# Earlier small-table lookups across group boundaries, a reordered turn list and a paired staging buffer in the W1 split

A Trainium2 kernel in raw Bass, reviewed for correctness before it was run.

## The reference

~~~python
import numpy as np
import jax
import jax.numpy as jnp
def _softmax(x, axis=-1):
    return jax.nn.softmax(x, axis=axis)
def _gelu(x):
    return jax.nn.gelu(x, approximate=True)
def _silu(x):
    return jax.nn.silu(x)
def _sigmoid(x):
    return jax.nn.sigmoid(x)
def _layernorm(x, axis=-1, eps=1e-05):
    m = jnp.mean(x, axis=axis, keepdims=True)
    v = jnp.var(x, axis=axis, keepdims=True)
    return (x - m) / jnp.sqrt(v + eps)
def _scatter_add(tgt, idx, src, axis=0):
    return tgt.at[idx].add(src)
def _segment_sum(src, seg, n):
    return jax.ops.segment_sum(src, seg, n)
kernel_name = 'mk_dlrm_tower_d1_rec_r8_24401c'
def setup_inputs(seed: int=0):
    np.random.seed(seed)
    _w = jnp.asarray
    def _rec_inputs():
        import jax
        import jax.numpy as jnp
        _tk = jax.random.key(seed)
        dense_ctx = jax.random.normal(jax.random.fold_in(_tk, 190), (2048, 16), jnp.float32)
        ids = jnp.stack([jax.random.randint(jax.random.fold_in(_tk, 200 + f), (2048,), 0, v, jnp.int32) for f, v in enumerate([1250, 1000, 1250, 1250, 1250, 1250, 125000, 12500, 1000, 1250, 12500, 1250, 1000, 1250, 12500, 12500, 12500, 1000, 1000, 1250, 1000, 1250, 1000, 1250, 1000, 1250, 1250])], axis=1)
        tbl_0 = 0.05 * jax.random.normal(jax.random.fold_in(_tk, 500 + 0), (1250, 128), jnp.float32)
        tbl_1 = 0.05 * jax.random.normal(jax.random.fold_in(_tk, 500 + 1), (1000, 128), jnp.float32)
        tbl_2 = 0.05 * jax.random.normal(jax.random.fold_in(_tk, 500 + 2), (1250, 128), jnp.float32)
        tbl_3 = 0.05 * jax.random.normal(jax.random.fold_in(_tk, 500 + 3), (1250, 128), jnp.float32)
        tbl_4 = 0.05 * jax.random.normal(jax.random.fold_in(_tk, 500 + 4), (1250, 128), jnp.float32)
        tbl_5 = 0.05 * jax.random.normal(jax.random.fold_in(_tk, 500 + 5), (1250, 128), jnp.float32)
        tbl_6 = 0.05 * jax.random.normal(jax.random.fold_in(_tk, 500 + 6), (125000, 128), jnp.float32)
        tbl_7 = 0.05 * jax.random.normal(jax.random.fold_in(_tk, 500 + 7), (12500, 128), jnp.float32)
        tbl_8 = 0.05 * jax.random.normal(jax.random.fold_in(_tk, 500 + 8), (1000, 128), jnp.float32)
        tbl_9 = 0.05 * jax.random.normal(jax.random.fold_in(_tk, 500 + 9), (1250, 128), jnp.float32)
        tbl_10 = 0.05 * jax.random.normal(jax.random.fold_in(_tk, 500 + 10), (12500, 128), jnp.float32)
        tbl_11 = 0.05 * jax.random.normal(jax.random.fold_in(_tk, 500 + 11), (1250, 128), jnp.float32)
        tbl_12 = 0.05 * jax.random.normal(jax.random.fold_in(_tk, 500 + 12), (1000, 128), jnp.float32)
        tbl_13 = 0.05 * jax.random.normal(jax.random.fold_in(_tk, 500 + 13), (1250, 128), jnp.float32)
        tbl_14 = 0.05 * jax.random.normal(jax.random.fold_in(_tk, 500 + 14), (12500, 128), jnp.float32)
        tbl_15 = 0.05 * jax.random.normal(jax.random.fold_in(_tk, 500 + 15), (12500, 128), jnp.float32)
        tbl_16 = 0.05 * jax.random.normal(jax.random.fold_in(_tk, 500 + 16), (12500, 128), jnp.float32)
        tbl_17 = 0.05 * jax.random.normal(jax.random.fold_in(_tk, 500 + 17), (1000, 128), jnp.float32)
        tbl_18 = 0.05 * jax.random.normal(jax.random.fold_in(_tk, 500 + 18), (1000, 128), jnp.float32)
        tbl_19 = 0.05 * jax.random.normal(jax.random.fold_in(_tk, 500 + 19), (1250, 128), jnp.float32)
        tbl_20 = 0.05 * jax.random.normal(jax.random.fold_in(_tk, 500 + 20), (1000, 128), jnp.float32)
        tbl_21 = 0.05 * jax.random.normal(jax.random.fold_in(_tk, 500 + 21), (1250, 128), jnp.float32)
        tbl_22 = 0.05 * jax.random.normal(jax.random.fold_in(_tk, 500 + 22), (1000, 128), jnp.float32)
        tbl_23 = 0.05 * jax.random.normal(jax.random.fold_in(_tk, 500 + 23), (1250, 128), jnp.float32)
        tbl_24 = 0.05 * jax.random.normal(jax.random.fold_in(_tk, 500 + 24), (1000, 128), jnp.float32)
        tbl_25 = 0.05 * jax.random.normal(jax.random.fold_in(_tk, 500 + 25), (1250, 128), jnp.float32)
        tbl_26 = 0.05 * jax.random.normal(jax.random.fold_in(_tk, 500 + 26), (1250, 128), jnp.float32)
        _rk = jax.random.fold_in(_tk, 7)
        W_top1 = 0.0521996 * jax.random.normal(jax.random.fold_in(_tk, 801), (367, 512), jnp.float32)
        W_top2 = 0.0441942 * jax.random.normal(jax.random.fold_in(_tk, 802), (512, 256), jnp.float32)
        W_top3 = 0.0625 * jax.random.normal(jax.random.fold_in(_tk, 803), (256, 1), jnp.float32)
        b_top1 = jnp.zeros((512,), jnp.float32)
        b_top2 = jnp.zeros((256,), jnp.float32)
        return (dense_ctx, ids, tbl_0, tbl_1, tbl_2, tbl_3, tbl_4, tbl_5, tbl_6, tbl_7, tbl_8, tbl_9, tbl_10, tbl_11, tbl_12, tbl_13, tbl_14, tbl_15, tbl_16, tbl_17, tbl_18, tbl_19, tbl_20, tbl_21, tbl_22, tbl_23, tbl_24, tbl_25, tbl_26, W_top1, b_top1, W_top2, b_top2, W_top3)
    dense_ctx, ids, tbl_0, tbl_1, tbl_2, tbl_3, tbl_4, tbl_5, tbl_6, tbl_7, tbl_8, tbl_9, tbl_10, tbl_11, tbl_12, tbl_13, tbl_14, tbl_15, tbl_16, tbl_17, tbl_18, tbl_19, tbl_20, tbl_21, tbl_22, tbl_23, tbl_24, tbl_25, tbl_26, W_top1, b_top1, W_top2, b_top2, W_top3 = _rec_inputs()
    def _L0_rec_setup():
        import jax, jax.numpy as jnp
        import numpy as np
        NUM_FEATURES = 27
        EMBED_DIM = 128
        BATCH = 4096
        key = jax.random.key(seed)
        inputs = jax.random.normal(key, (BATCH, NUM_FEATURES, EMBED_DIM), dtype=jnp.float32)
        return {'inputs': inputs}
    _L0_rec_all = _L0_rec_setup()
    _L0_rec_in = {k: v for k, v in _L0_rec_all.items() if k in ()}
    del _L0_rec_all
    return {'dense_ctx': dense_ctx, 'ids': ids, 'tbl_0': tbl_0, 'tbl_1': tbl_1, 'tbl_2': tbl_2, 'tbl_3': tbl_3, 'tbl_4': tbl_4, 'tbl_5': tbl_5, 'tbl_6': tbl_6, 'tbl_7': tbl_7, 'tbl_8': tbl_8, 'tbl_9': tbl_9, 'tbl_10': tbl_10, 'tbl_11': tbl_11, 'tbl_12': tbl_12, 'tbl_13': tbl_13, 'tbl_14': tbl_14, 'tbl_15': tbl_15, 'tbl_16': tbl_16, 'tbl_17': tbl_17, 'tbl_18': tbl_18, 'tbl_19': tbl_19, 'tbl_20': tbl_20, 'tbl_21': tbl_21, 'tbl_22': tbl_22, 'tbl_23': tbl_23, 'tbl_24': tbl_24, 'tbl_25': tbl_25, 'tbl_26': tbl_26, 'W_top1': W_top1, 'b_top1': b_top1, 'W_top2': W_top2, 'b_top2': b_top2, 'W_top3': W_top3}
def reference(dense_ctx, ids, tbl_0, tbl_1, tbl_2, tbl_3, tbl_4, tbl_5, tbl_6, tbl_7, tbl_8, tbl_9, tbl_10, tbl_11, tbl_12, tbl_13, tbl_14, tbl_15, tbl_16, tbl_17, tbl_18, tbl_19, tbl_20, tbl_21, tbl_22, tbl_23, tbl_24, tbl_25, tbl_26, W_top1, b_top1, W_top2, b_top2, W_top3):
    import jax
    import jax.numpy as jnp
    def _L0_rec_ref(inputs):
        import jax, jax.numpy as jnp
        import numpy as np
        NUM_FEATURES = 27
        EMBED_DIM = 128
        BATCH = 4096
        interactions = jnp.einsum('bnd,bmd->bnm', inputs, inputs)
        n = inputs.shape[1]
        i, j = jnp.triu_indices(n, k=1)
        return interactions[:, i, j]
    e = jnp.stack([tbl_0[ids[:, 0]], tbl_1[ids[:, 1]], tbl_2[ids[:, 2]], tbl_3[ids[:, 3]], tbl_4[ids[:, 4]], tbl_5[ids[:, 5]], tbl_6[ids[:, 6]], tbl_7[ids[:, 7]], tbl_8[ids[:, 8]], tbl_9[ids[:, 9]], tbl_10[ids[:, 10]], tbl_11[ids[:, 11]], tbl_12[ids[:, 12]], tbl_13[ids[:, 13]], tbl_14[ids[:, 14]], tbl_15[ids[:, 15]], tbl_16[ids[:, 16]], tbl_17[ids[:, 17]], tbl_18[ids[:, 18]], tbl_19[ids[:, 19]], tbl_20[ids[:, 20]], tbl_21[ids[:, 21]], tbl_22[ids[:, 22]], tbl_23[ids[:, 23]], tbl_24[ids[:, 24]], tbl_25[ids[:, 25]], tbl_26[ids[:, 26]]], axis=1)
    z = _L0_rec_ref(e)
    z = z.reshape(z.shape[0], -1)
    h = jnp.concatenate([z, dense_ctx], axis=1)
    h = jnp.maximum(h @ W_top1 + b_top1, 0.0)
    h = jnp.maximum(h @ W_top2 + b_top2, 0.0)
    y = h @ W_top3
    return y
_drawn_inputs = setup_inputs
def setup_inputs(seed=0):
    import zlib
    import numpy as np
    out = dict(_drawn_inputs(seed))
    spreads = {'b_top1': (0.0, 0.1), 'b_top2': (0.0, 0.1)}
    factors = {}
    for name, (base, spread) in spreads.items():
        noise = np.random.default_rng([zlib.crc32(name.encode()), seed]).standard_normal(out[name].shape)
        drawn = base * np.exp(spread * noise) if base else spread * noise
        out[name] = jnp.asarray(drawn.astype(out[name].dtype))
    for name, factor in factors.items():
        out[name] = (out[name] * factor).astype(out[name].dtype)
    return out
~~~

## The kernel before

This version passed the check below.

~~~python
from contextlib import ExitStack
import numpy as np
import concourse.bass as bass
from concourse import mybir
P = 128
FEATURES = 27
DIM = 128
BATCH = 2048
CTX = 16
HID1, HID2 = 512, 256
TILES = BATCH // P
GROUP = 2
GROUPS = TILES // GROUP
PAIRS = (GROUPS - 2) // 2
WIDE = GROUP * P
QUAD = 32
QUADS = P // QUAD
SLOT = 7
UNIT_SETS = 8
UNIT = UNIT_SETS * QUADS
UNITS = WIDE // UNIT
SMALL_ROWS = 1000
CHUNKS = 8
ROWS_P = SMALL_ROWS // CHUNKS
SMALL = 8
LARGE = FEATURES - SMALL
TURNS = (LARGE + 3) // 4
GROUP_TURNS = SMALL // 2 + GROUP * TURNS
PER_BANK = GROUP_TURNS // 2
CTX_AT = P - QUAD
def turn_slots(k):
    return min(4, LARGE - 4 * k)
ORDER = [("tile", 0, 0)]
for i in range(SMALL // 2):
    ORDER += [("tile", 0, i + 1), ("small", 2 * i)]
ORDER += [("tile", 1, k) for k in range(TURNS)]
def small_turn(k):
    return ORDER.index(("small", k - k % 2))
def tile_turn(s, k):
    return ORDER.index(("tile", s, k))
def tower(nc, ids, ids_small, large_tables, small_tables, ctx_t, w1_upper, w1_lower, b1, w2, b2, w3, out):
    fp32, fp32r, int32 = mybir.dt.float32, mybir.dt.float32r, mybir.dt.int32
    ACT = mybir.ActivationFunctionType
    ALU = mybir.AluOpType
    with ExitStack() as stack:
        def sb(name, shape, dt=fp32):
            return stack.enter_context(nc.sbuf_tensor(name, shape, dt))
        def sem(name):
            return stack.enter_context(nc.semaphore(name))
        ids_sb = sb("ids_sb", [P, TILES * LARGE], int32)
        ids_now = sb("ids_now", [P, GROUP, LARGE], int32)
        rows = sb("rows", [P, GROUP, LARGE, DIM])
        side = sb("side", [P, BATCH])
        ids_row = sb("ids_row", [SMALL, WIDE], fp32r)
        picks = sb("picks", [SMALL, SMALL, P], fp32r)
        row_no = sb("row_no", [P, CHUNKS])
        raw = sb("raw", [P, 2, 2, HID1])
        row_int = sb("row_int", [P, CHUNKS], int32)
        table_h = sb("table_h", [P, SMALL, CHUNKS, DIM], fp32r)
        table_l = sb("table_l", [P, SMALL, CHUNKS, DIM], fp32r)
        onehot = sb("onehot", [P, 2, CHUNKS, WIDE], fp32r)
        emb = sb("emb", [P, WIDE, QUAD])
        inter_h = sb("inter_h", [P, 2, SLOT, WIDE], fp32r)
        inter_l = sb("inter_l", [P, 2, SLOT, WIDE], fp32r)
        hid1 = sb("hid1", [P, HID1 // P, WIDE])
        hid2 = sb("hid2", [P, HID2 // P, WIDE])
        raw_table = emb[:, :, :].rearrange("p b f -> p (b f)").rearrange("p (n c) -> p n c", n=SMALL)
        w2_sb = sb("w2_sb", [P, HID1 // P, HID2])
        raw_w1 = [raw[:, 0], raw[:, 1]] + [
            a[:, :, :].rearrange("p a b -> p (a b)").rearrange("p (h n) -> p h n", h=2) for a in (hid1, w2_sb)]
        low_h = inter_h[:, 1, 0:HID1 // WIDE, :].rearrange("p m b -> p (m b)")
        low_raw = hid2[:, :, :].rearrange("p c b -> p (c b)")
        w1_sb = sb("w1_sb", [P, SLOT, HID1], fp32r)
        w3_sb = sb("w3_sb", [P, HID2 // P])
        b1_sb = sb("b1_sb", [P, HID1 // P])
        b2_sb = sb("b2_sb", [P, HID2 // P])
        ident = sb("ident", [P, P])
        y_sb = sb("y_sb", [P, TILES])
        ps_t = [stack.enter_context(nc.psum_tensor(f"ps_t{i}", [P, 4 * P], fp32)) for i in range(2)]
        ps_g = [stack.enter_context(nc.psum_tensor(f"ps_g{i}", [P, UNIT_SETS, P], fp32)) for i in range(2)]
        ps_h = stack.enter_context(nc.psum_tensor("ps_h", [P, 2, WIDE], fp32))
        ps_i = stack.enter_context(nc.psum_tensor("ps_i", [P, 2, WIDE], fp32))
        ids_in = sem("ids_in")
        ids_staged = sem("ids_staged")
        pool_passed = sem("pool_passed")
        ids_small_in = sem("ids_small_in")
        ctx_in = sem("ctx_in")
        weights_in = sem("weights_in")
        table_in = [sem(f"table_in_{n}") for n in range(SMALL)]
        table_high = sem("table_high")
        table_split = sem("table_split")
        w1_in = [sem(f"w1_in_{j}") for j in range(SLOT)]
        w1_high = sem("w1_high")
        w1_split = sem("w1_split")
        const_zero = sem("const_zero")
        const_made = sem("const_made")
        pads_zero = sem("pads_zero")
        picks_made = sem("picks_made")
        row_no_made = sem("row_no_made")
        low_made = sem("low_made")
        ids_row_ready = sem("ids_row_ready")
        ids_spread = sem("ids_spread")
        onehot_ready = [sem(f"onehot_ready_{i}") for i in range(2)]
        onehot_used = [sem(f"onehot_used_{i}") for i in range(2)]
        rows_in = [[sem(f"rows_in_{s}_{k}") for k in range(TURNS)] for s in range(GROUP)]
        transposed = sem("transposed")
        turn_out = [sem(f"turn_out_{i}") for i in range(2)]
        unit_done = sem("unit_done")
        unit_high = sem("unit_high")
        unit_low = sem("unit_low")
        layer1_done = sem("layer1_done")
        layer1_out = sem("layer1_out")
        layer2_done = sem("layer2_done")
        layer2_out = sem("layer2_out")
        layer3_done = sem("layer3_done")
        layer3_out = sem("layer3_out")
        out_stored = sem("out_stored")
        def block_aps(u, j, q, inter):
            n = min(SLOT, FEATURES - q * SLOT)
            to = inter[QUAD * q:QUAD * (q + 1), 0:n, u * UNIT:(u + 1) * UNIT]
            of = ps_g[u % 2][QUAD * j:QUAD * (j + 1), :, j * FEATURES + q * SLOT:j * FEATURES + q * SLOT + n]
            return to.rearrange("p m (c b) -> p b c m", b=QUADS)[:, j], of
        block = stack.enter_context(nc.Block())
        @block.sync
        def _(sp):
            sp.dma_start(ids_sb[:, :], ids).then_inc(ids_in, 16)
            sp.dma_start(side[0:SMALL, :].bitcast(int32), ids_small).then_inc(ids_small_in, 16)
            for n in range(SMALL):
                sp.dma_start(raw_table[0:ROWS_P, n, :], small_tables[n].rearrange("(p c) d -> p (c d)", c=CHUNKS)
                             ).then_inc(table_in[n], 16)
            sp.wait_ge(picks_made, 1)
            for j in range(SLOT):
                if j >= len(raw_w1):
                    sp.wait_ge(w1_split, j + 1 - len(raw_w1))
                sp.dma_start(raw_w1[j % len(raw_w1)][:, 0, :], w1_upper[:, j, :]).then_inc(w1_in[j], 16)
                sp.dma_start(raw_w1[j % len(raw_w1)][:, 1, :], w1_lower[:, j, :]).then_inc(w1_in[j], 16)
            for copy in range(2):
                sp.dma_start(side[CTX_AT + copy * CTX:CTX_AT + (copy + 1) * CTX, :], ctx_t).then_inc(ctx_in, 16)
            sp.wait_ge(w1_split, SLOT)
            sp.dma_start(w2_sb[:, :, :], w2).then_inc(weights_in, 16)
            sp.dma_start(b1_sb[:, :], b1).then_inc(weights_in, 16)
            sp.dma_start(b2_sb[:, :], b2).then_inc(weights_in, 16)
            sp.dma_start(w3_sb[:, :], w3).then_inc(weights_in, 16)
            sp.wait_ge(layer3_out, GROUPS + 1)
            sp.dma_start(out, y_sb[:, :]).then_inc(out_stored, 16)
            sp.wait_ge(out_stored, 16)
        @block.gpsimd
        def _(pool):
            def gather_tile(indices, s):
                for i in range(LARGE):
                    nc.gpsimd.indirect_dma_start(
                        rows[:, s, i, :], None, large_tables[i],
                        bass.IndirectOffsetOnAxis(ap=indices[:, i:i + 1], axis=0),
                    ).then_inc(rows_in[s][i // 4], 16)
            nc.gpsimd.memset(ident[:, :], 0.0).then_inc(const_zero, 1)
            nc.gpsimd.memset(hid1[0:SMALL, :, :], 0.0).then_inc(const_zero, 1)
            pool.wait_ge(const_zero, 2)
            nc.gpsimd.affine_select(out=ident[:, :], in_=ident[:, :], compare_op=ALU.not_equal, fill=1.0,
                                    base=0, pattern=[[-1, P]], channel_multiplier=1).then_inc(const_made, 1)
            block_of = hid1[0:SMALL, :, :].rearrange("p c d -> p (c d)").rearrange("p (k d) -> p k d", k=SMALL)
            nc.gpsimd.affine_select(out=block_of, in_=block_of, compare_op=ALU.not_equal, fill=1.0,
                                    base=0, pattern=[[-1, SMALL], [0, P]], channel_multiplier=1).then_inc(const_made, 1)
            nc.gpsimd.iota(row_int[:, :], pattern=[[1, CHUNKS]], base=0,
                           channel_multiplier=CHUNKS).then_inc(const_made, 1)
            pool.wait_ge(ids_in, 16)
            for s in range(GROUP):
                gather_tile(ids_sb[:, s * LARGE:(s + 1) * LARGE], s)
            with pool.Fori(1, GROUPS) as g:
                for s in range(GROUP):
                    pool.wait_ge(transposed, (g - 1) * (GROUP * TURNS) + (s + 1) * TURNS)
                    pool.sem_inc(pool_passed, 1)
                    nc.gpsimd.tensor_copy(ids_now[:, s, :], ids_sb[:, bass.ds(g * (GROUP * LARGE) + s * LARGE, LARGE)]
                                          ).then_inc(ids_staged, 1)
                    pool.wait_ge(ids_staged, (g - 1) * GROUP + (s + 1))
                    pool.sem_inc(pool_passed, 1)
                    gather_tile(ids_now[:, s, :], s)
        @block.tensor
        def _(pe):
            def spread_ids(k, g):
                for i in range(2):
                    last = nc.tensor.matmul(ps_i[:, i, :], picks[:, k + i, :], ids_row[:, :], start=True, stop=True)
                last.then_inc(ids_spread, 1)
            def look_up_small(k, g):
                turn = small_turn(k)
                pe.wait_ge(onehot_ready[k % 2], g * (SMALL // 2) + (k // 2 + 1))
                if k % 2 == 1 and k + 1 < SMALL:
                    spread_ids(k + 1, g)
                if k % 2 == 0:
                    pe.wait_ge(turn_out[turn % 2], g * PER_BANK + (turn // 2 + 1))
                to = ps_t[turn % 2][:, (k % 2) * WIDE:(k % 2 + 1) * WIDE]
                for c in range(CHUNKS):
                    for part in (table_h, table_l):
                        last = nc.tensor.matmul(to, part[0:ROWS_P, k, c, :], onehot[0:ROWS_P, k % 2, c, :],
                                                start=(c == 0 and part is table_h),
                                                stop=(c == CHUNKS - 1 and part is table_l))
                last.then_inc(onehot_used[k % 2], 1)
            def transpose(s, k, g):
                turn = tile_turn(s, k)
                pe.wait_ge(rows_in[s][k], (g + 1) * (16 * turn_slots(k)))
                pe.wait_ge(turn_out[turn % 2], g * PER_BANK + (turn // 2 + 1))
                for i in range(turn_slots(k)):
                    last = nc.tensor.transpose(ps_t[turn % 2][:, i * P:(i + 1) * P], rows[:, s, 4 * k + i, :],
                                               ident[:, :])
                last.then_inc(transposed, 1)
            def layer1(c, g, parity):
                if c == 0:
                    pe.wait_ge(unit_low, (g + 1) * UNITS + 2)
                    pe.wait_ge(layer3_out, g + 1)
                else:
                    pe.wait_ge(layer1_out, g * (HID1 // P) + c)
                for part in (inter_h, inter_l):
                    for j in range(SLOT):
                        last = nc.tensor.matmul(ps_h[:, c % 2, :], w1_sb[:, j, c * P:(c + 1) * P], part[:, parity, j, :],
                                                start=(j == 0 and part is inter_h),
                                                stop=(j == SLOT - 1 and part is inter_l))
                last.then_inc(layer1_done, 1)
            def layer2(c, g):
                if c == 0:
                    pe.wait_ge(layer1_out, (g + 1) * (HID1 // P))
                else:
                    pe.wait_ge(layer2_out, g * (HID2 // P) + c)
                for j in range(HID1 // P):
                    last = nc.tensor.matmul(ps_h[:, c, :], w2_sb[:, j, c * P:(c + 1) * P], hid1[:, j, :],
                                            start=(j == 0), stop=(j == HID1 // P - 1))
                last.then_inc(layer2_done, 1)
            def layer3(g):
                pe.wait_ge(layer2_out, (g + 1) * (HID2 // P))
                for s in range(GROUP):
                    for j in range(HID2 // P):
                        last = nc.tensor.matmul(ps_h[:, 0, s:s + 1], hid2[:, j, s * P:(s + 1) * P], w3_sb[:, j:j + 1],
                                                start=(j == 0), stop=(j == HID2 // P - 1))
                last.then_inc(layer3_done, 1)
            def multiply(u, g):
                pe.wait_ge(unit_low, g * UNITS + (u + 1))
                for c in range(UNIT_SETS):
                    b = u * UNIT + c * QUADS
                    last = nc.tensor.matmul(
                        ps_g[u % 2][:, c, 0:QUADS * FEATURES].rearrange("p (b f) -> p b f", b=QUADS),
                        emb[:, b:b + QUADS, :].rearrange("p b f -> p (b f)"),
                        emb[:, b:b + QUADS, 0:FEATURES], start=True, stop=True)
                last.then_inc(unit_done, 1)
            def group(g, parity, first=False, final=False):
                for kind, *which in ORDER:
                    if kind == "tile":
                        transpose(*which, g)
                        if which == [1, 1] and not first:
                            layer1(2, g - 1, 1 - parity)
                    else:
                        for k in (which[0], which[0] + 1):
                            if first:
                                pe.wait_ge(table_split, k + 1)
                            look_up_small(k, g)
                        if not first and which[0] in (2, 4):
                            layer1(which[0] // 2 - 1, g - 1, 1 - parity)
                        if not final and which[0] == SMALL - 2:
                            pe.wait_ge(ids_row_ready, g + 2)
                            spread_ids(0, g + 1)
                if not first:
                    layer1(3, g - 1, 1 - parity)
                for i in range(2):
                    pe.wait_ge(turn_out[i], (g + 1) * PER_BANK + 1)
                for u in range(UNITS):
                    multiply(u, g)
                    if not first:
                        if u in (1, 3):
                            layer2(u // 2, g - 1)
                        if u == 5:
                            layer3(g - 1)
            pe.wait_ge(const_made, 3)
            pe.wait_ge(picks_made, 1)
            pe.wait_ge(ids_row_ready, 1)
            spread_ids(0, 0)
            pe.wait_ge(pads_zero, 1)
            group(0, 0, first=True)
            pe.wait_ge(w1_split, SLOT)
            pe.wait_ge(weights_in, 16 * 4)
            with pe.Fori(0, PAIRS) as pair:
                group(pair * 2 + 1, 1)
                group(pair * 2 + 2, 0)
            group(GROUPS - 1, 1, final=True)
            for c in range(HID1 // P):
                layer1(c, GROUPS - 1, 1)
            for c in range(HID2 // P):
                layer2(c, GROUPS - 1)
            layer3(GROUPS - 1)
        @block.scalar
        def _(act):
            def copy_small(k, g):
                turn = small_turn(k)
                act.wait_ge(onehot_used[1], g * (SMALL // 2) + (k // 2 + 2))
                nc.scalar.copy(emb[:, :, LARGE + k:LARGE + k + 2], ps_t[turn % 2][:, :].rearrange("p (f b) -> p b f", f=2)
                               ).then_inc(turn_out[turn % 2], 1)
            def copy_tile(s, k, g):
                turn, n = tile_turn(s, k), turn_slots(k)
                act.wait_ge(transposed, g * (GROUP * TURNS) + (s * TURNS + k + 1))
                nc.scalar.copy(emb[:, s * P:(s + 1) * P, 4 * k:4 * k + n],
                               ps_t[turn % 2][:, 0:n * P].rearrange("p (f b) -> p b f", f=n)
                               ).then_inc(turn_out[turn % 2], 1)
            def layer1_act(c, g):
                act.wait_ge(layer1_done, g * (HID1 // P) + (c + 1))
                nc.scalar.activation(hid1[:, c, :], ps_h[:, c % 2, :], ACT.Relu, bias=b1_sb[:, c:c + 1]
                                     ).then_inc(layer1_out, 1)
            def layer2_act(c, g):
                act.wait_ge(layer2_done, g * (HID2 // P) + (c + 1))
                nc.scalar.activation(hid2[:, c, :], ps_h[:, c, :], ACT.Relu, bias=b2_sb[:, c:c + 1]
                                     ).then_inc(layer2_out, 1)
            def layer3_act(g):
                act.wait_ge(layer3_done, g + 1)
                nc.scalar.copy(y_sb[:, bass.ds(g * GROUP, GROUP)], ps_h[:, 0, 0:GROUP]).then_inc(layer3_out, 1)
            def high_parts(u, g, parity):
                act.wait_ge(unit_done, g * UNITS + (u + 1))
                for j in range(QUADS):
                    for q in range(QUADS):
                        to, of = block_aps(u, j, q, inter_h[:, parity])
                        last = nc.scalar.copy(to, of)
                    last.then_inc(unit_high, 1)
            def group(g, parity, first=False):
                for kind, *which in ORDER:
                    if kind == "small":
                        copy_small(*which, g)
                        if not first and which[0] in (2, 4):
                            layer1_act(which[0] // 2 - 1, g - 1)
                        continue
                    copy_tile(*which, g)
                    if which == [1, 1] and not first:
                        layer1_act(2, g - 1)
                nc.scalar.copy(inter_h[CTX_AT:P, parity, SLOT - 1, :], side[CTX_AT:P, bass.ds(g * WIDE, WIDE)])
                if not first:
                    layer1_act(3, g - 1)
                for u in range(UNITS):
                    high_parts(u, g, parity)
                    if not first:
                        if u in (1, 3):
                            layer2_act(u // 2, g - 1)
                        if u == 5:
                            layer3_act(g - 1)
            act.sem_inc(turn_out[0], 1)
            act.sem_inc(turn_out[1], 1)
            act.sem_inc(layer3_out, 1)
            for n in range(SMALL):
                act.wait_ge(table_in[n], 16)
                nc.scalar.copy(table_h[0:ROWS_P, n, :, :].rearrange("p c d -> p (c d)"), raw_table[0:ROWS_P, n, :]
                               ).then_inc(table_high, 1)
            for j in range(SLOT):
                act.wait_ge(w1_in[j], 32)
                nc.scalar.copy(w1_sb[:, j, :], raw_w1[j % len(raw_w1)][:, 0, :])
                if j:
                    act.wait_ge(w1_split, j)
                nc.scalar.copy(low_h, raw_w1[j % len(raw_w1)][:, 1, :]).then_inc(w1_high, 1)
            act.wait_ge(table_split, SMALL)
            act.wait_ge(ctx_in, 32)
            act.wait_ge(weights_in, 16 * 4)
            group(0, 0, first=True)
            with act.Fori(0, PAIRS) as pair:
                group(pair * 2 + 1, 1)
                group(pair * 2 + 2, 0)
            group(GROUPS - 1, 1)
            for c in range(HID1 // P):
                layer1_act(c, GROUPS - 1)
            for c in range(HID2 // P):
                layer2_act(c, GROUPS - 1)
            layer3_act(GROUPS - 1)
        @block.vector
        def _(dve):
            def cast_ids(g):
                nc.vector.tensor_copy(ids_row[:, :], side[0:SMALL, bass.ds(g * WIDE, WIDE)].bitcast(int32)
                                      ).then_inc(ids_row_ready, 1)
            def compare(k, g):
                dve.wait_ge(ids_spread, g * (SMALL // 2) + (k // 2 + 1))
                dve.wait_ge(onehot_used[k % 2], g * (SMALL // 2) + (k // 2 + 1))
                nc.vector.tensor_tensor(
                    onehot[0:ROWS_P, k % 2, :, :],
                    ps_i[0:ROWS_P, k % 2, :].unsqueeze(1).to_broadcast([ROWS_P, CHUNKS, WIDE]),
                    row_no[0:ROWS_P, :].unsqueeze(2).to_broadcast([ROWS_P, CHUNKS, WIDE]),
                    ALU.is_equal).then_inc(onehot_ready[k % 2], 1)
            def split_table(n):
                dve.wait_ge(table_high, n + 1)
                high = table_h[0:ROWS_P, n, :, :].rearrange("p c d -> p (c d)").bitcast(fp32)
                nc.vector.tensor_tensor(table_l[0:ROWS_P, n, :, :].rearrange("p c d -> p (c d)"),
                                        raw_table[0:ROWS_P, n, :], high, ALU.subtract).then_inc(table_split, 1)
            def split_weights(j):
                dve.wait_ge(w1_high, j + 1)
                nc.vector.tensor_tensor(low_raw, raw_w1[j % len(raw_w1)][:, 1, :], low_h.bitcast(fp32), ALU.subtract
                                        ).then_inc(low_made, 1)
                dve.wait_ge(low_made, j + 1)
                nc.vector.tensor_tensor(w1_sb[:, j, :], w1_sb[:, j, :].bitcast(fp32), low_raw, ALU.add
                                        ).then_inc(w1_split, 1)
            def low_parts(g, parity):
                for u in range(UNITS):
                    for j in range(QUADS):
                        dve.wait_ge(unit_high, g * (UNITS * QUADS) + (u * QUADS + j + 1))
                        if u == 0 and j == 0:
                            nc.vector.tensor_tensor(
                                inter_l[CTX_AT:P, parity, SLOT - 1, :], side[CTX_AT:P, bass.ds(g * WIDE, WIDE)],
                                inter_h[CTX_AT:P, parity, SLOT - 1, :].bitcast(fp32), ALU.subtract)
                        for q in range(QUADS):
                            to, of = block_aps(u, j, q, inter_l[:, parity])
                            high, _ = block_aps(u, j, q, inter_h[:, parity])
                            last = nc.vector.tensor_tensor(to, of, high.bitcast(fp32), ALU.subtract)
                    last.then_inc(unit_low, 1)
            dve.sem_inc(onehot_used[0], 1)
            dve.sem_inc(onehot_used[1], 1)
            dve.sem_inc(unit_low, 2)
            dve.wait_ge(const_made, 3)
            nc.vector.tensor_copy(picks[:, :, :], hid1[0:SMALL, :, :].rearrange("p c d -> p (c d)")
                                  .rearrange("p (k d) -> p k d", k=SMALL)).then_inc(picks_made, 1)
            nc.vector.tensor_copy(row_no[:, :], row_int[:, :]).then_inc(row_no_made, 1)
            dve.wait_ge(ids_small_in, 16)
            cast_ids(0)
            dve.wait_ge(row_no_made, 1)
            for k in range(2):
                compare(k, 0)
            for n in range(SMALL):
                split_table(n)
            dve.wait_ge(table_split, SMALL)
            nc.vector.memset(emb[:, :, FEATURES:QUAD], 0.0).then_inc(pads_zero, 1)
            for j in range(SLOT):
                split_weights(j)
            for k in range(2, SMALL):
                compare(k, 0)
            cast_ids(1)
            for k in range(2):
                compare(k, 1)
            dve.wait_ge(ctx_in, 32)
            low_parts(0, 0)
            with dve.Fori(0, PAIRS) as pair:
                for now, parity in ((pair * 2 + 1, 1), (pair * 2 + 2, 0)):
                    for k in range(2, SMALL):
                        compare(k, now)
                    cast_ids(now + 1)
                    for k in range(2):
                        compare(k, now + 1)
                    low_parts(now, parity)
            for k in range(2, SMALL):
                compare(k, GROUPS - 1)
            low_parts(GROUPS - 1, 1)
def spread_rows(w_top1, order):
    upper = np.zeros((P, SLOT, HID1), w_top1.dtype)
    lower = np.zeros((P, SLOT, HID1), w_top1.dtype)
    place = np.argsort(order)
    first, second = (place[i] for i in np.triu_indices(FEATURES, k=1))
    n, m = np.minimum(first, second), np.maximum(first, second)
    upper[QUAD * (m // SLOT) + n, m % SLOT] = w_top1[:len(first)]
    lower[QUAD * (n // SLOT) + m, n % SLOT] = w_top1[:len(first)]
    upper[CTX_AT:CTX_AT + CTX, SLOT - 1] = w_top1[len(first):]
    lower[CTX_AT + CTX:P, SLOT - 1] = w_top1[len(first):]
    return upper, lower
def kernel(**inputs):
    import concourse.bacc as bacc
    from concourse.bass_utils import run_bass_kernel_spmd
    nc = bacc.Bacc("TRN2", target_bir_lowering=False, num_devices=1)
    arrays = {}
    def dram(name, a):
        arrays[name] = a = np.ascontiguousarray(a)
        return nc.dram_tensor(name, a.shape, mybir.dt.from_np(a.dtype), kind="ExternalInput").ap()
    x = {name: np.asarray(a) for name, a in inputs.items()}
    tables = [x[f"tbl_{f}"] for f in range(FEATURES)]
    small = [f for f in range(FEATURES) if len(tables[f]) == SMALL_ROWS]
    large = [f for f in range(FEATURES) if len(tables[f]) != SMALL_ROWS]
    upper, lower = spread_rows(x["W_top1"], large + small)
    out = nc.dram_tensor("y", (BATCH, 1), mybir.dt.float32, kind="ExternalOutput").ap()
    by_tile = x["ids"].reshape(P, TILES, FEATURES)
    tower(
        nc,
        dram("ids", by_tile[:, :, large].reshape(P, TILES * LARGE)),
        dram("ids_small", by_tile[:, :, small].transpose(2, 1, 0).reshape(SMALL, BATCH)),
        [dram(f"tbl_{f}", tables[f]) for f in large],
        [dram(f"tbl_{f}", tables[f]) for f in small],
        dram("dense_ctx", x["dense_ctx"].reshape(P, TILES, CTX).transpose(2, 1, 0).reshape(CTX, BATCH)),
        dram("w1_upper", upper),
        dram("w1_lower", lower),
        dram("b1", x["b_top1"].reshape(HID1 // P, P).T),
        dram("w2", x["W_top2"].reshape(HID1 // P, P, HID2).transpose(1, 0, 2)),
        dram("b2", x["b_top2"].reshape(HID2 // P, P).T),
        dram("w3", x["W_top3"].reshape(HID2 // P, P).T),
        out.rearrange("(p t) o -> p (t o)", p=P),
    )
    results = run_bass_kernel_spmd(nc, [arrays], core_ids=[0]).results[0]
    return results["y"]
~~~

## The change

The change overlaps the one-hot lookups of the next group with the multiply phase of the current one. The pair ("small", 0) becomes the first turn, its lookups are issued after units 4 and 5 of the previous group, and the vector engine makes compares 2 and 3 inside `low_parts`. In the prologue, `low_h` gets two buffers so that the scalar engine can round the next slice of W1 while the vector engine still splits the last one. The scalar engine also waits for the later weights only after group 0.

~~~diff
--- before.py
+++ after.py
@@ -29,11 +29,11 @@
 PER_BANK = GROUP_TURNS // 2
 CTX_AT = P - QUAD
 def turn_slots(k):
     return min(4, LARGE - 4 * k)
-ORDER = [("tile", 0, 0)]
-for i in range(SMALL // 2):
-    ORDER += [("tile", 0, i + 1), ("small", 2 * i)]
+ORDER = [("small", 0), ("tile", 0, 0), ("tile", 0, 1)]
+for i in range(1, SMALL // 2):
+    ORDER += [("small", 2 * i), ("tile", 0, i + 1)]
 ORDER += [("tile", 1, k) for k in range(TURNS)]
 def small_turn(k):
     return ORDER.index(("small", k - k % 2))
 def tile_turn(s, k):
@@ -67,9 +67,9 @@
         raw_table = emb[:, :, :].rearrange("p b f -> p (b f)").rearrange("p (n c) -> p n c", n=SMALL)
         w2_sb = sb("w2_sb", [P, HID1 // P, HID2])
         raw_w1 = [raw[:, 0], raw[:, 1]] + [
             a[:, :, :].rearrange("p a b -> p (a b)").rearrange("p (h n) -> p h n", h=2) for a in (hid1, w2_sb)]
-        low_h = inter_h[:, 1, 0:HID1 // WIDE, :].rearrange("p m b -> p (m b)")
+        low_h = [inter_h[:, 1, i * 2:(i + 1) * 2, :].rearrange("p m b -> p (m b)") for i in range(2)]
         low_raw = hid2[:, :, :].rearrange("p c b -> p (c b)")
         w1_sb = sb("w1_sb", [P, SLOT, HID1], fp32r)
         w3_sb = sb("w3_sb", [P, HID2 // P])
         b1_sb = sb("b1_sb", [P, HID1 // P])
@@ -201,17 +201,17 @@
                 for i in range(turn_slots(k)):
                     last = nc.tensor.transpose(ps_t[turn % 2][:, i * P:(i + 1) * P], rows[:, s, 4 * k + i, :],
                                                ident[:, :])
                 last.then_inc(transposed, 1)
-            def layer1(c, g, parity):
+            def layer1(c, g, parity, to=None):
                 if c == 0:
                     pe.wait_ge(unit_low, (g + 1) * UNITS + 2)
                     pe.wait_ge(layer3_out, g + 1)
                 else:
                     pe.wait_ge(layer1_out, g * (HID1 // P) + c)
                 for part in (inter_h, inter_l):
                     for j in range(SLOT):
-                        last = nc.tensor.matmul(ps_h[:, c % 2, :], w1_sb[:, j, c * P:(c + 1) * P], part[:, parity, j, :],
+                        last = nc.tensor.matmul(to if to is not None else ps_h[:, c % 2, :], w1_sb[:, j, c * P:(c + 1) * P], part[:, parity, j, :],
                                                 start=(j == 0 and part is inter_h),
                                                 stop=(j == SLOT - 1 and part is inter_l))
                 last.then_inc(layer1_done, 1)
             def layer2(c, g):
@@ -239,9 +239,9 @@
                         emb[:, b:b + QUADS, :].rearrange("p b f -> p (b f)"),
                         emb[:, b:b + QUADS, 0:FEATURES], start=True, stop=True)
                 last.then_inc(unit_done, 1)
             def group(g, parity, first=False, final=False):
-                for kind, *which in ORDER:
+                for kind, *which in ORDER if first else ORDER[1:]:
                     if kind == "tile":
                         transpose(*which, g)
                         if which == [1, 1] and not first:
                             layer1(2, g - 1, 1 - parity)
@@ -260,8 +260,10 @@
                 for i in range(2):
                     pe.wait_ge(turn_out[i], (g + 1) * PER_BANK + 1)
                 for u in range(UNITS):
                     multiply(u, g)
+                    if not final and u in (4, 5):
+                        look_up_small(u - 4, g + 1)
                     if not first:
                         if u in (1, 3):
                             layer2(u // 2, g - 1)
                         if u == 5:
@@ -343,15 +345,15 @@
                                ).then_inc(table_high, 1)
             for j in range(SLOT):
                 act.wait_ge(w1_in[j], 32)
                 nc.scalar.copy(w1_sb[:, j, :], raw_w1[j % len(raw_w1)][:, 0, :])
-                if j:
-                    act.wait_ge(w1_split, j)
-                nc.scalar.copy(low_h, raw_w1[j % len(raw_w1)][:, 1, :]).then_inc(w1_high, 1)
+                if j >= 2:
+                    act.wait_ge(w1_split, j - 1)
+                nc.scalar.copy(low_h[j % 2], raw_w1[j % len(raw_w1)][:, 1, :]).then_inc(w1_high, 1)
             act.wait_ge(table_split, SMALL)
             act.wait_ge(ctx_in, 32)
+            group(0, 0, first=True)
             act.wait_ge(weights_in, 16 * 4)
-            group(0, 0, first=True)
             with act.Fori(0, PAIRS) as pair:
                 group(pair * 2 + 1, 1)
                 group(pair * 2 + 2, 0)
             group(GROUPS - 1, 1)
@@ -379,14 +381,14 @@
                 nc.vector.tensor_tensor(table_l[0:ROWS_P, n, :, :].rearrange("p c d -> p (c d)"),
                                         raw_table[0:ROWS_P, n, :], high, ALU.subtract).then_inc(table_split, 1)
             def split_weights(j):
                 dve.wait_ge(w1_high, j + 1)
-                nc.vector.tensor_tensor(low_raw, raw_w1[j % len(raw_w1)][:, 1, :], low_h.bitcast(fp32), ALU.subtract
+                nc.vector.tensor_tensor(low_raw, raw_w1[j % len(raw_w1)][:, 1, :], low_h[j % 2].bitcast(fp32), ALU.subtract
                                         ).then_inc(low_made, 1)
                 dve.wait_ge(low_made, j + 1)
                 nc.vector.tensor_tensor(w1_sb[:, j, :], w1_sb[:, j, :].bitcast(fp32), low_raw, ALU.add
                                         ).then_inc(w1_split, 1)
-            def low_parts(g, parity):
+            def low_parts(g, parity, final=False):
                 for u in range(UNITS):
                     for j in range(QUADS):
                         dve.wait_ge(unit_high, g * (UNITS * QUADS) + (u * QUADS + j + 1))
                         if u == 0 and j == 0:
@@ -397,8 +399,10 @@
                             to, of = block_aps(u, j, q, inter_l[:, parity])
                             high, _ = block_aps(u, j, q, inter_h[:, parity])
                             last = nc.vector.tensor_tensor(to, of, high.bitcast(fp32), ALU.subtract)
                     last.then_inc(unit_low, 1)
+                    if not final and u in (5, 7):
+                        compare(2 + u // 7, g + 1)
             dve.sem_inc(onehot_used[0], 1)
             dve.sem_inc(onehot_used[1], 1)
             dve.sem_inc(unit_low, 2)
             dve.wait_ge(const_made, 3)
@@ -424,17 +428,17 @@
             dve.wait_ge(ctx_in, 32)
             low_parts(0, 0)
             with dve.Fori(0, PAIRS) as pair:
                 for now, parity in ((pair * 2 + 1, 1), (pair * 2 + 2, 0)):
-                    for k in range(2, SMALL):
+                    for k in range(4, SMALL):
                         compare(k, now)
                     cast_ids(now + 1)
                     for k in range(2):
                         compare(k, now + 1)
                     low_parts(now, parity)
-            for k in range(2, SMALL):
+            for k in range(4, SMALL):
                 compare(k, GROUPS - 1)
-            low_parts(GROUPS - 1, 1)
+            low_parts(GROUPS - 1, 1, final=True)
 def spread_rows(w_top1, order):
     upper = np.zeros((P, SLOT, HID1), w_top1.dtype)
     lower = np.zeros((P, SLOT, HID1), w_top1.dtype)
     place = np.argsort(order)
~~~

## The check

The check is the build for the chip, then a run in the instruction-level simulator with its race detector on. The run must end, and the outputs must be finite and agree with the reference within bounds. The ways it can end:

A. it passes
B. a data race: two accesses to the same memory (SBUF, PSUM or DRAM) that nothing orders, a PSUM bank conflict among them
C. a semaphore race: a wait that different increments can meet, or an increment or clear that is not ordered with a wait and can change what the wait sees
D. deadlock or hang: instructions wait on each other for ever, whether the build finds the cycle, the simulator stops, or the run times out
E. NaN or inf turns up in an output or on the way
F. wrong values: finite, but they differ from the reference by more than the check allows
G. a read of memory that was never written or still holds another tile's data, or an access out of bounds
H. the build refuses the kernel: no space, an operand or instruction that the hardware rules do not allow, or a check of the builder such as low-precision accumulation
I. the chip stops the program with an error

## The review, before the run

**Turn list.** The new `ORDER` still has 14 entries. Small pairs take turns 0, 3, 5 and 7; tiles take 1, 2, 4, 6 and 8 to 13. Each `ps_t` bank gets seven turns, so `PER_BANK` = 7 holds. Tile order is unchanged, so the `transposed` counts on the pool and scalar engines still match.

**Early lookups, `ps_t[0]`.** PE passes `pe.wait_ge(turn_out[i], (g + 1) * PER_BANK + 1)` before the multiplies, so every copy of group g has left bank 0. Lookups 0 and 1 of g+1 then fill its two halves. `copy_small(0, g+1)` waits `onehot_used[1] >= 4(g+1)+2`, which only lookup 1 of g+1 can complete. Turn 2 reuses the bank after `turn_out[0] >= 7(g+1)+2`. Safe.

**`emb`.** The scalar engine writes features 19 and 20 of g+1 only after `high_parts(7, g)` has waited for all eight `unit_done` counts. No multiply still reads. Safe.

**`ps_i`, `ids_row`, `onehot`.** `spread_ids(2, g+1)` follows both `onehot_ready` waits, so compares 0 and 1 have read `ps_i`. Compare 2 needs `ids_spread >= 4(g+1)+2` and `onehot_used[0] >= 4(g+1)+2`; lookups 1 and 0 supply exactly these. `cast_ids(now+1)` comes after compare 7, whose `ids_spread` wait covers the last read of the old ids.

**Deadlock.** Compares 0 and 1 of g+1 precede `low_parts(g)` on DVE. Multiply 5 needs low units only through 3, so lookup 1 is reached before DVE stops at compare 2 after unit 5. Compare 3 needs only lookup 1. Compares 2 and 3 of group 7 run in `low_parts(6)`. `final` suppresses the lookups and compares of a ninth group. No cycle found.

**Moved `weights_in` wait.** Group 0 on the scalar engine uses neither bias. PE still waits for the weights before the loop. Safe.

**`low_h`.** The two views cover slots 0:2 and 2:4 of `inter_h` parity 1, each 512 wide. Slice j reuses the view of j-2 after `act.wait_ge(w1_split, j - 1)`, when split j-2 has finished. Parity 1 is next written over these slots in group 1, behind PE's `w1_split` wait. Safe.

**`low_raw`, the least trusted place.** It remains one buffer, a view of `hid2`. `split_weights(j)` writes it with the subtract and reads it with the add.

In the old code ACT waited `w1_split >= j` before it raised `w1_high` to j+1. DVE's `wait_ge(w1_high, j + 1)` therefore also proved that add j-1 had finished. The new wait proves only that split j-2 has finished.

For j=1, ACT waits for no split at all: `w1_high` can reach 2 while add 0 still reads `low_raw`, and subtract 1 then overwrites it. `low_made >= j` orders the two subtracts with each other but says nothing about the add. Only DVE program order separates add j-1 from subtract j.

The Trainium skill's VectorE page says its drain between operations does not make a same-engine read-after-write safe. It does not report a write-after-read failure, and an in-order datapath would probably give right values.

The kernel itself guards the same kind of hazard elsewhere. `dve.wait_ge(table_split, SMALL)` before the `emb` memset waits for DVE's own reads of `raw_table`, since ACT's reads are already covered by `table_high`. No equivalent wait on `w1_split` stands before the subtract. A detector that requires a semaphore between any two conflicting accesses would report it; one that accepts in-order write-after-read would not.

**Space, rules, numerics.** PSUM still uses eight banks and no SBUF allocation is added. Operand dtypes and the high/low sums are unchanged.

Chances: A 0.43, B 0.49, C 0.01, D 0.03, E 0.005, F 0.015, G 0.01, H 0.005, I 0.005.

Forecast: B

## The result

The version failed with a data race.

~~~text
RaceCondition: Single-core race (core 0)
WRITE(hid2) without proper synchronization with prior op READ(hid2) which is DVE instruction #16, but this WRITE is only synchronized with DVE instructions through #15.
Prior Instruction I-2921 : DVE TensorTensor wait:S[low_made]>=1 out=[dt.float32r@w1_sb_set:[[3584, 128], [1, 512]]] in=[dt.float32@w1_sb_set:[[3584, 128], [1, 512]], dt.float32@hid2_set:[[512, 128], [1, 512]]] op=AluOpType.add  update:S[w1_split]++1
Current Instruction I-2923 : DVE TensorTensor wait:S[w1_high]>=2 out=[dt.float32@hid2_set:[[512, 128], [1, 512]]] in=[dt.float32@raw_set+1536:[[2048, 128], [1, 512]], dt.float32@inter_h_set+2304:[[3584, 128], [1, 512]]] op=AluOpType.subtract  update:S[low_made]++1
~~~

## The repair

A later version passed the same check. Against the failing version:

~~~diff
--- before.py
+++ after.py
@@ -69,7 +69,6 @@
         raw_w1 = [raw[:, 0], raw[:, 1]] + [
             a[:, :, :].rearrange("p a b -> p (a b)").rearrange("p (h n) -> p h n", h=2) for a in (hid1, w2_sb)]
         low_h = [inter_h[:, 1, i * 2:(i + 1) * 2, :].rearrange("p m b -> p (m b)") for i in range(2)]
-        low_raw = hid2[:, :, :].rearrange("p c b -> p (c b)")
         w1_sb = sb("w1_sb", [P, SLOT, HID1], fp32r)
         w3_sb = sb("w3_sb", [P, HID2 // P])
         b1_sb = sb("b1_sb", [P, HID1 // P])
@@ -382,10 +381,11 @@
                                         raw_table[0:ROWS_P, n, :], high, ALU.subtract).then_inc(table_split, 1)
             def split_weights(j):
                 dve.wait_ge(w1_high, j + 1)
-                nc.vector.tensor_tensor(low_raw, raw_w1[j % len(raw_w1)][:, 1, :], low_h[j % 2].bitcast(fp32), ALU.subtract
+                low = raw_w1[j % len(raw_w1)][:, 1, :]
+                nc.vector.tensor_tensor(low, low, low_h[j % 2].bitcast(fp32), ALU.subtract
                                         ).then_inc(low_made, 1)
                 dve.wait_ge(low_made, j + 1)
-                nc.vector.tensor_tensor(w1_sb[:, j, :], w1_sb[:, j, :].bitcast(fp32), low_raw, ALU.add
+                nc.vector.tensor_tensor(w1_sb[:, j, :], w1_sb[:, j, :].bitcast(fp32), low, ALU.add
                                         ).then_inc(w1_split, 1)
             def low_parts(g, parity, final=False):
                 for u in range(UNITS):
~~~

## Which parts matter

Each of these was run through the same check:

- only the part of the repair at lines 385 to 388 (from `nc.vector.tensor_tensor(low_raw, raw_w1[j % len(raw_w1)][:, 1, :], low`) of the failing version: passed the check

## Why

**The fault.** Three things meet in the W1 split of the prologue.

- `low_raw = hid2[:, :, :].rearrange("p c b -> p (c b)")` is one buffer for all seven slices.
- `split_weights(j)` writes it with the subtract and reads it with the add.
- The scalar engine's guard changed from `if j:` with `act.wait_ge(w1_split, j)` to `if j >= 2:` with `act.wait_ge(w1_split, j - 1)`.

The old guard did two jobs. It protected the single `low_h`, and it ordered `low_raw`: the scalar engine raised `w1_high` to j+1 only once add j-1 had completed. So `dve.wait_ge(w1_high, j + 1)` told the vector engine that its own previous add was done.

The change gave `low_h` two buffers and loosened the wait to match, but `low_raw` stayed single. For slice 1 the scalar engine now waits for no split. For later slices `w1_split >= j - 1` covers adds only through j-2. In both cases add j-1 is left uncovered.

**The message, counted out.** The vector engine's data instructions run in this order:

- #1 and #2: the copies into `picks` and `row_no`.
- #3: `cast_ids(0)`.
- #4 and #5: compares 0 and 1.
- #6 to #13: the eight `split_table` subtracts.
- #14: the memset of the pads.
- #15: subtract 0.
- #16: add 0.

This agrees with the tool. The prior instruction, named #16, carries `wait:S[low_made]>=1` and `op=AluOpType.add`, so it is the add of slice 0. The current one carries `wait:S[w1_high]>=2`, so it is the subtract of slice 1. Its offsets fit too: `raw_set+1536` is the second half of `raw[:, 1]`, and `inter_h_set+2304` is parity 1, slot 2, which is `low_h[1]`.

The wait on `low_made` before add 0 proves #15. Nothing proves #16 before the write to `hid2`. That is the report: synchronized "through #15". It is a write after a read on one engine, held apart only by program order.

**The repair.** Lines 385 to 388 replace `low_raw` with `low = raw_w1[j % len(raw_w1)][:, 1, :]`. The subtract works in place on the slice's own raw lower half, and the add reads it there. That part alone passed the check. Deleting the definition of `low_raw` only removes a name that is no longer used.

Adjacent slices now use different buffers, because `raw_w1` has four. A buffer returns four slices later, and that reuse has a full chain (j below is the slice being loaded again):

- The sync engine waits `w1_split` at `j + 1 - len(raw_w1)` before loading it again.
- The scalar engine waits for `w1_in` before rounding it.
- The vector engine waits for `w1_high` before subtracting.

The scalar engine's read of the raw half also precedes the in-place write, since `w1_high` is raised by that very copy. The shared buffer is gone, so this is a cure and does not merely quiet the check. It keeps the overlap that the paired `low_h` was meant to give.

The same run clears the rest of the change under this check. The new turn list, the early lookups, the moved compares and the moved `weights_in` wait all remain in the version that passed.

**Not settled.** A smaller alternative is `dve.wait_ge(w1_split, j)` before the subtract when j is at least 1 (not run). Whether the failing version would have given right numbers was not run either; the tool stopped on the order, not on a value.

## On a chip

Harm on a chip is not shown. The Trainium skill's VectorE page warns that the drain between operations does not make a same-engine read-after-write safe, but it gives no measurement for a later instruction's write over an earlier instruction's read at the same addresses. Both operations here are `tensor_tensor` on four-byte data (the add writes float32r), and that page gives fp32 `tensor_tensor` only the one-element-per-cycle mode, so the later write plausibly trails the earlier read; no run on a chip was made.

## The review in hindsight

The review named the buffer, the two instructions and the letter. The deciding step was to ask what the old `act.wait_ge(w1_split, j)` had proved besides the freedom of `low_h`: "DVE's `wait_ge(w1_high, j + 1)` therefore also proved that add j-1 had finished." It then checked that `low_made` could not stand in, and concluded "Only DVE program order separates add j-1 from subtract j." The tool's #15 and #16 are exactly that gap at slice 1.

The one open point was whether the detector accepts program order for a write after a read on one engine, which left B at 0.49 against A at 0.43. The review used the right evidence from the code, the existing `dve.wait_ge(table_split, SMALL)` before the memset, which guards the vector engine's own earlier reads. The message settles it: program order on the vector engine is not enough for this check. No real flaw stands in the trace, and its findings of safety elsewhere agree with the run of the repaired part.

## What to carry to other kernels

When a wait is loosened because one buffer was doubled, list every other buffer whose order ran through that wait, including those reached by a round trip through another engine. For each one, check that the loosened wait or some other wait still covers its last reader before it is written again. This race check does not take program order on the vector engine as ordering a later write after an earlier read, so a single scratch buffer reused by consecutive vector instructions needs a wait that covers the last reader, or an explicit drain after it.
